# A change to a kernel

A Trainium2 kernel in Tile. Each change is traced through the code before it is run; then its result is given, and at the end why.

## The inputs

From the reference program:

~~~python
kernel_name = 'mk_conv_attn_hybrid_d4_conv_nchw256_e68af1'
~~~

The reference program's inputs, by name, type and shape:

~~~text
x: float32 [4, 256, 32, 32]
L0_conv_norm_g: float32 [256]
L0_conv_norm_b: float32 [256]
L0_conv_in_w: float32 [772, 256]
L0_conv_conv_w: float32 [512, 4]
L0_conv_conv_b: float32 [512]
L0_conv_dt_bias: float32 [4]
L0_conv_A_log: float32 [4]
L0_conv_Dp: float32 [4]
L0_conv_rms_w: float32 [256]
L0_conv_out_w: float32 [256, 256]
L0_conv_se1_w: float32 [64, 256]
L0_conv_se1_b: float32 [64]
L0_conv_se2_w: float32 [256, 64]
L0_conv_se2_b: float32 [256]
L1_conv_g_w: float32 [1, 256]
L1_conv_g_b: float32 [1]
L1_conv_theta_w: float32 [1, 256]
L1_conv_theta_b: float32 [1]
L1_conv_phi_w: float32 [1, 256]
L1_conv_phi_b: float32 [1]
L1_conv_w_w: float32 [256, 1]
L1_conv_w_b: float32 [256]
L1_conv_bn_gamma: float32 [256]
L1_conv_bn_beta: float32 [256]
L2_attn_Wq: float32 [256, 256]
L2_attn_bq: float32 [256]
L2_attn_Wk: float32 [256, 256]
L2_attn_bk: float32 [256]
L2_attn_Wv: float32 [256, 256]
L2_attn_bv: float32 [256]
L2_ffn_Wg: float32 [256, 8]
L2_ffn_bg: float32 [8]
L2_ffn_W1: float32 [8, 256, 1024]
L2_ffn_b1: float32 [8, 1024]
L2_ffn_W2: float32 [8, 1024, 256]
L2_ffn_b2: float32 [8, 256]
L3_attn_W_qk: float32 [2, 256, 256]
L3_attn_b_qk: float32 [2, 256]
L3_attn_W_v: float32 [256, 256]
L3_attn_b_v: float32 [256]
L3_attn_gamma: float32 [256]
L3_attn_beta: float32 [256]
L3_ffn_U_i: float32 [256, 256]
L3_ffn_V_i: float32 [256, 256]
L3_ffn_b_i: float32 [256]
L3_ffn_U_f: float32 [256, 256]
L3_ffn_V_f: float32 [256, 256]
L3_ffn_b_f: float32 [256]
L3_ffn_U_c: float32 [256, 256]
L3_ffn_V_c: float32 [256, 256]
L3_ffn_b_c: float32 [256]
L3_ffn_U_o: float32 [256, 256]
L3_ffn_V_o: float32 [256, 256]
L3_ffn_b_o: float32 [256]
~~~

## The kernel

This version passes the check below. Parts that the changes do not touch are left out, as marked.

~~~python
from contextlib import ExitStack
from types import SimpleNamespace
import concourse.bass as bass
import concourse.tile as tile
from concourse import mybir
from concourse._compat import with_exitstack
from concourse.masks import make_identity, make_lower_triangular, make_upper_triangular
F32 = mybir.dt.float32
BF16 = mybir.dt.bfloat16
I32 = mybir.dt.int32
AF = mybir.ActivationFunctionType
ALU = mybir.AluOpType
# ... lines 13 to 15 left out
P = 128
B = 4
L = 1024
T = B * L
D = 256
C = D // P
W = 512
NBLK = T // W
BPI = L // W
NT = T // P
TPI = L // P
TPB = W // P
EPS = 1e-5
NH = 4
HD = 64
NXBC = 4
DCONV = 4
NSE = 64
E = 8
HID = 1024
NHC = HID // P
TW = 256
SUB = TW // P
NE = NT - TPI
EARLY = (2 * NE * P - E * (TW - 1)) // TW
TILES = (2 * T + E * (TW - 1)) // TW - EARLY
FIRM = 2 * T // TW + E // 2 - EARLY
G = 16
AWAY = 1024.0
NMOE = C * HID + NHC * D + NHC + D
NG = 3
# ... lines 47 to 53 stand in the diff
ROWS = {
    "dt_bias": 4, "A_log": 4, "Dp": 4, "g_b": 1, "theta_b": 1, "phi_b": 1,
    "bv": 256, "bg": 8, "b_v": 256, "b_lstm": 768,
}
NCOL = sum(COLS.values())
NROW = sum(ROWS.values())
IN_ORDER = {
    mybir.EngineType.PE, mybir.EngineType.DVE, mybir.EngineType.Activation, mybir.EngineType.Pool
}
NW = {"w_l0": 260 + 512 + 256 + 64, "w_l2": 768 + 8, "w_l3": 768, "w_u": 768, "w_v": 768}
ZDT = D + NH
def _bc(ap, axis, n):
    a = ap.unsqueeze(axis)
    shape = list(a.shape)
    shape[axis] = n
    return a.to_broadcast(shape)
def _setup(s):
# ... lines 71 to 73 left out
    rows = s.const.tile([P, NROW], F32, name="rows")
    nc.scalar.dma_start(rows, s.d["rows"].to_broadcast([P, NROW]))
    s.col, s.row = {}, {}
    for held, sizes, src in ((s.col, COLS, cols), (s.row, ROWS, rows)):
        at = 0
        for name, n in sizes.items():
            held[name] = src[:, at : at + n]
            at += n
    s.ident = s.const.tile([P, P], F32, name="ident")
    make_identity(nc, s.ident)
    s.upper = s.const.tile([P, P], F32, name="upper")
    make_upper_triangular(nc, s.upper, diag=True)
    s.lower = s.const.tile([P, P], F32, name="lower")
    make_lower_triangular(nc, s.lower, diag=False)
# ... lines 88 to 92 left out
    s.power = s.const.tile([P, TPI], F32, name="power")
# ... lines 94 to 96 left out
    s.acc = s.dram.tile([T + P, D], F32, name="acc")
    zero = s.const.tile([P, D + 2], F32, name="zero")
    nc.gpsimd.memset(zero, 0.0)
    for v in (s.xn, s.acc):
# ... lines 101 to 113 left out
def _normalise(s, pool, dst, src, mv):
    _scaled(s, dst, src, mv, _rstd(s, pool, mv))
# ... lines 116 to 121 left out
def _scaled(s, dst, src, mv, rstd):
    for j in range(dst.shape[1]):
        s.nc.vector.tensor_scalar(
            dst[:, j, :], src[:, j, :], mv[:, j, 0:1], rstd[:, j : j + 1],
            ALU.subtract, ALU.mult,
        )
def _turn(s, p, src, k):
    for j in range(src.shape[1]):
        s.nc.tensor.transpose(p[:, j, :], src[:, j, bass.ts(k, P)], s.ident)
def _layer0_and_1(s):
    nc, tc = s.nc, s.tc
    off = DCONV - 1
    with ExitStack() as ctx:
        keep = ctx.enter_context(tc.tile_pool(name="l0_keep", bufs=1))
        w = keep.tile([P, C, NW["w_l0"]], F32, name="w_l0")
# ... lines 137 to 150 stand in the diff
            zs=[keep.tile([P, TPI, D], F32, name=f"zs{b}") for b in range(B)],
            dtr=keep.tile([P, NT, NH], F32, name="dtr"),
            ss=keep.tile([P, NT], F32, name="ss"),
# ... lines 154 to 178 stand in the diff
        one = ctx.enter_context(tc.tile_pool(name="proj_one", bufs=1))
        pool = ctx.enter_context(tc.tile_pool(name="proj", bufs=2))
        ps = ctx.enter_context(tc.tile_pool(name="proj_ps", bufs=3, space=PSUM))
        turner = one.tile([P, C, 3 + P], F32, name="turner")
        for k in range(C):
# ... lines 184 to 189 stand in the diff
            x = pool.tile([P, C, W], F32, name="x", bufs=3)
            for k in range(C):
                nc.sync.dma_start(x[:, k, :], s.d["x"][b, k * P : (k + 1) * P, t0 : t0 + W])
            for j in range(TPB):
                n = i * TPB + j
                p = ps.tile([P, C, 3 + P], F32, name="p_x", bufs=2)
                for k in range(C):
                    nc.tensor.matmul(
                        p[:, k, :], x[:, k, bass.ts(j, P)], turner[:, k, :], start=True, stop=True
                    )
                nc.scalar.copy(s.rows[:, n, :].rearrange("p (k q) -> p k q", k=C), p[:, :, 3:])
                nc.vector.tensor_copy(v.of_x[:, n], p[:, :, :3])
            at = slice(i * TPB, (i + 1) * TPB)
            held[i] = _moments(s, pool, lambda j: s.rows[:, i * TPB + j, :], TPB)
            un = pool.tile([P, TPB, D], F32, name="un")
            _normalise(s, pool, un, s.rows[:, at, :], held[i])
            nc.gpsimd.tensor_add(s.rows[:, at, :], s.rows[:, at, :], _bc(v.beta, 1, TPB))
            held[i] = un
        def turn(i):
            u = pool.tile([P, C, W], F32, name="u")
            for k in range(C):
                p = ps.tile([P, W], F32, name="p_w", bufs=4)
                _turn(s, p.rearrange("p (j t) -> p j t", t=P), held[i], k)
                nc.scalar.activation(
                    u[:, k, :], p, AF.Identity,
                    bias=s.col["norm_b"][:, k : k + 1], scale=s.col["norm_g"][:, k : k + 1],
                )
            held[i] = u
        def project(i):
            u = held.pop(i)
            b, t0 = divmod(i * W, L)
            for j in range(TPB):
                n = t0 // P + j
                p = ps.tile([P, ZDT], F32, name="p_z", bufs=2)
                for k in range(C):
                    nc.tensor.matmul(
                        p, u[:, k, bass.ts(j, P)], v.w_zdt[:, k, :], start=k == 0, stop=k == C - 1
                    )
                nc.scalar.activation(v.zs[b][:, n, :], p[:, :D], AF.Silu)
                nc.vector.tensor_add(v.dtr[:, b * TPI + n, :], p[:, D:], s.row["dt_bias"])
            for m in range(NXBC):
                p = ps.tile([P, W], F32, name="p_w", bufs=4)
                for k in range(C):
                    nc.tensor.matmul(
                        p, v.w_xbc[:, k, bass.ts(m, P)], u[:, k, :], start=k == 0, stop=k == C - 1
                    )
# ... lines 236 to 253 stand in the diff
        for i in range(NBLK):
            if i + 2 < NBLK:
                load(i + 2)
            if i + 1 < NBLK:
                turn(i + 1)
# ... lines 259 to 266 stand in the diff
    dt = keep.tile(shape, F32, name="dt")
    a = keep.tile(shape, F32, name="a")
    head = keep.tile(shape, F32, name="head")
    total = keep.tile(shape, F32, name="total")
    tail = keep.tile(shape, F32, name="tail")
    e = pool.tile(shape, F32, name="e", bufs=1)
    nc.vector.scalar_tensor_tensor(e, dtr, -1.0, dtr, ALU.mult, ALU.max)
    nc.scalar.activation(e, e, AF.Exp, scale=-1.0)
    e1 = pool.tile(shape, F32, name="e1", bufs=1)
    nc.vector.tensor_scalar_add(e1, e, 1.0)
    num = pool.tile(shape, F32, name="num", bufs=1)
    nc.scalar.activation(num, e1, AF.Ln)
    none = pool.tile(shape, F32, name="none", bufs=1)
    nc.vector.tensor_single_scalar(none, e1, 1.0, ALU.is_equal)
    nc.vector.tensor_add(num, num, none)
    den = pool.tile(shape, F32, name="den", bufs=1)
    nc.vector.scalar_tensor_tensor(den, e1, -1.0, none, ALU.add, ALU.add)
    nc.vector.reciprocal(den, den)
    nc.vector.tensor_mul(num, num, den)
    nc.vector.tensor_mul(num, num, e)
    nc.vector.scalar_tensor_tensor(dt, dtr, 0.0, num, ALU.max, ALU.add)
    na = pool.tile([P, NH], F32, name="na")
    nc.scalar.activation(na, s.row["A_log"], AF.Exp)
    nc.vector.scalar_tensor_tensor(a, dt, -1.0, _bc(na, 1, NT), ALU.mult, ALU.mult)
    flat = a.rearrange("p n h -> p (n h)")
    for mat, dst in ((s.upper, head), (s.ones, total), (s.lower, tail)):
        p = ps.tile([P, ZDT], F32, name="p_z", bufs=2)[:, : NT * NH]
        nc.tensor.matmul(p, mat, flat, start=True, stop=True)
# ... lines 295 to 360 stand in the diff
        for j in range(TPB):
            n = i * TPB + j
            nc.vector.tensor_scalar_mul(diag[:, j, :], s.ident, rstd[:, n : n + 1])
        for k in range(C):
            p = small(P, W)
            for j in range(TPB):
                nc.tensor.matmul(
                    p[:, bass.ts(j, P)], v.zs[b][:, i * TPB + j, bass.ts(k, P)], diag[:, j, :],
                    start=True, stop=True,
                )
            nc.scalar.activation(
                yT[:, k, bass.ts(i, W)], p, AF.Identity, accum_out=part[:, k, i : i + 1]
# ... lines 373 to 416 stand in the diff
        pool = ctx.enter_context(tc.tile_pool(name="l1", bufs=1))
        ps = ctx.enter_context(tc.tile_pool(name="l1_ps", bufs=1, space=PSUM))
        def new(name, *shape):
            return pool.tile([P, *shape], F32, name=name)
        w2, wg = new("w2", C), new("wg", C)
        nc.gpsimd.tensor_mul(w2, s.col["w_w"], s.col["w_w"])
        nc.gpsimd.tensor_mul(wg, s.col["w_w"], s.col["bn_gamma"])
        all3 = new("all3", NT, 3)
        nc.vector.tensor_add(all3, v.of_x[:, :, 0, :], v.of_x[:, :, 1, :])
        nc.vector.tensor_add(all3, all3, v.of_y)
        g = new("g", NT)
        nc.vector.tensor_scalar(g, all3[:, :, 2], s.row["g_b"], 1.0 / L, ALU.add, ALU.mult)
        prod = new("prod", NT)
        nc.vector.scalar_tensor_tensor(
            prod, all3[:, :, 1], s.row["phi_b"], g, ALU.add, ALU.mult
        )
        dot = new("dot", B)
        nc.vector.tensor_reduce(dot, prod.rearrange("p (b n) -> p b n", b=B), AX.X, ALU.add)
# ... lines 435 to 437 left out
        nc.vector.scalar_tensor_tensor(
            y.rearrange("p (b n) -> p b n", b=B),
            all3[:, :, 0].rearrange("p (b n) -> p b n", b=B), s.row["theta_b"],
            _bc(dots, 2, TPI), ALU.add, ALU.mult,
        )
        def total(name, values):
            p = ps.tile([P, 1], F32, name=name)
            nc.tensor.matmul(p, s.ones, values, start=True, stop=True)
            mean = new(f"{name}_mean", 1)
            nc.vector.tensor_scalar_mul(mean, p, 1.0 / T)
            return mean
        part = new("part", 1)
        nc.vector.tensor_reduce(part, y, AX.X, ALU.add)
        mean = total("sum", part)
        nc.vector.tensor_scalar(y, y, mean, None, ALU.subtract)
        square = new("square", NT)
        part2 = new("part2", 1)
        nc.vector.scalar_tensor_tensor(square, y, 1.0, y, ALU.mult, ALU.mult, accum_out=part2)
        var = total("sum2", part2)
        scale = new("scale", C)
        nc.vector.tensor_scalar(scale, w2, var, EPS, ALU.mult, ALU.add)
        nc.gpsimd.tensor_tensor(scale, scale, s.power[:, :C], ALU.pow)
        nc.gpsimd.tensor_mul(scale, scale, wg)
        p = ps.tile([P, D], F32, name="p_row")
        for k in range(C):
            diag = new(f"diag{k}", P)
            nc.vector.tensor_scalar_mul(diag, s.ident, scale[:, k : k + 1])
            nc.tensor.matmul(p[:, bass.ts(k, P)], s.ones, diag, start=True, stop=True)
        s.l1_row = s.const.tile([P, D], F32, name="l1_row")
        nc.vector.tensor_copy(s.l1_row, p)
def _layer2_attention(s):
# ... lines 469 to 472 left out
    scale = D**-0.5
    own = s.choice = ExitStack()
    mine = own.enter_context(tc.tile_pool(name="choice", bufs=2))
    one = own.enter_context(tc.tile_pool(name="choice_ps", bufs=1, space=PSUM))
    with ExitStack() as ctx:
        keep = ctx.enter_context(tc.tile_pool(name="l2_keep", bufs=1))
        pool = ctx.enter_context(tc.tile_pool(name="l2", bufs=2))
        ps = ctx.enter_context(tc.tile_pool(name="l2_ps", bufs=2, space=PSUM))
        def wide():
            return ps.tile([P, W], F32, name="p_w", bufs=3)
        def slim():
            return wide()[:, :D]
        def single():
            return one.tile([P, W], F32, name="p_one")
        m_qk = keep.tile([P, C, D], F32, name="m_qk")
        b_qk = keep.tile([P, C], F32, name="b_qk")
        for m in range(C):
            p = slim()
            for k in range(C):
                nc.tensor.matmul(
                    p, wq[:, k, bass.ts(m, P)], wk[:, k, :], start=k == 0, stop=k == C - 1
                )
            nc.scalar.copy(m_qk[:, m, :], p)
            p = slim()
            for k in range(C):
                nc.tensor.matmul(
                    p[:, :1], wk[:, k, bass.ts(m, P)], s.col["bq"][:, k : k + 1],
# ... lines 500 to 502 left out
        def front(b):
            v = SimpleNamespace(
                u=pool.tile([P, C, L], F32, name="u"), q=pool.tile([P, C, L], F32, name="q"),
                v=pool.tile([P, TPI, D], F32, name="v"),
            )
            un = {}
            def norm(i, parts=1):
                n = b * TPI + i * TPB
                un[i] = pool.tile([P, TPB, D], F32, name="un")
                for lo in range(0, TPB, TPB // parts):
                    at = slice(lo, lo + TPB // parts)
                    mine = s.rows[:, n + at.start : n + at.stop, :]
                    for j in range(TPB // parts):
                        m = n + lo + j
                        nc.vector.scalar_tensor_tensor(
                            mine[:, j, :], s.l1_row, s.l1_y[:, m : m + 1], mine[:, j, :],
                            ALU.mult, ALU.add,
                        )
                    mv = _moments(s, pool, lambda j: mine[:, j, :], TPB // parts)
                    _normalise(s, pool, un[i][:, at, :], mine, mv)
            def turn(i):
                for k in range(C):
                    p = wide()
                    _turn(s, p.rearrange("p (j t) -> p j t", t=P), un[i], k)
                    dst = v.u[:, k, bass.ts(i, W)]
                    if k % 2:
                        nc.vector.tensor_copy(dst, p)
                    else:
                        nc.scalar.copy(dst, p)
            def query(i):
                for m in range(C):
                    p = wide()
                    for k in range(C):
                        nc.tensor.matmul(
                            p, m_qk[:, k, bass.ts(m, P)], v.u[:, k, bass.ts(i, W)],
# ... lines 538 to 556 left out
        def give(first, last, pool=mine, wide=wide):
# ... lines 558 to 562 left out
            held = {}
            def moments(lo, hi):
                mine = s.rows[:, lo:hi, :]
# ... lines 566 to 606 left out
        def scores(g):
# ... lines 608 to 620 left out
            total = pool.tile([P, 1], F32, name="total", bufs=4)
            nc.scalar.activation(
                pr, p.rearrange("p h w -> p (h w)"), AF.Exp, bias=top, scale=scale,
                accum_out=total,
# ... lines 625 to 627 left out
        def turned(pr):
            prT = pool.tile([P, TPI, P], F32, name="prT")
            for h in range(BPI):
# ... lines 631 to 635 left out
                dst = prT[:, h * TPB : (h + 1) * TPB, :].rearrange("p n t -> p (n t)")
# ... lines 637 to 654 left out
        now, before = scores(0), None
# ... lines 656 to 679 left out
        s.last = [lambda f=f: f() for f in give(NT - TPB, NT, wide=single)]
# ... lines 681 to 685 left out
        ps = ctx.enter_context(tc.tile_pool(name="moe_ps", bufs=2, space=PSUM))
# ... lines 687 to 743 left out
def _of_picks(s, pool, name, values, n):
    nc, v = s.nc, s.plan
    small = pool.tile([P, E], BF16, name=f"{name}_e")
    nc.vector.tensor_copy(small, values)
    mine = pool.tile([P, 2 * n, E], BF16, name="mine", bufs=1)
# ... lines 749 to 834 left out
def _table(s, pool, p_t, tab):
# ... lines 836 to 841 left out
    for g in range(2 * n // G):
# ... lines 843 to 847 left out
        right = pool.tile([P, G, 2, h], BF16, name="right")
# ... lines 849 to 863 left out
    row = pool.tile([P, h], F32, name="row", bufs=1)
# ... lines 865 to 874 left out
    v.before = pool.tile([P, NT + 1, E], F32, name="before")
# ... lines 876 to 885 left out
            ("rows", [tiles * SUB], I32), ("second", [tiles * SUB, 2], F32),
# ... lines 887 to 902 left out
def _fetch(s, pool):
# ... lines 904 to 915 left out
    def rows(tab, i):
# ... lines 917 to 924 left out
    f.weights, f.rows, f.at = weights, rows, at
# ... lines 926 to 931 left out
def _expert_tiles(s, pool, ps, tiles, aside=None):
# ... lines 933 to 944 left out
    for i, (tab, number) in enumerate(tiles):
        wt, mine = f.held.pop(0), f.got.pop(0)
# ... lines 947 to 966 left out
        for j in range(SUB):
# ... lines 968 to 974 left out
            tc.keep_in_program_order(
                nc.vector.scalar_tensor_tensor(
                    gate[:, :2], mine[j][:, D:], 1.0, tab.second[:, n, :], ALU.mult, ALU.mult,
                    accum_out=gate[:, 2:],
# ... lines 979 to 987 left out
def _layer3_attention(s):
# ... lines 989 to 991 left out
    with ExitStack() as ctx:
        u, a, lam, b_q = s.u, s.a, s.lam, s.b_q
        keep = ctx.enter_context(tc.tile_pool(name="l3_keep", bufs=1))
# ... lines 995 to 999 left out
        with ExitStack() as body:
            pool = body.enter_context(tc.tile_pool(name="l3", bufs=2))
            ps = body.enter_context(tc.tile_pool(name="l3_ps", bufs=2, space=PSUM))
            def front(b):
                un = pool.tile([P, TPI, D], F32, name="un")
                mine = s.rows[:, b * TPI : (b + 1) * TPI, :]
                for i in range(BPI):
# ... lines 1007 to 1011 left out
                    for k in range(C):
                        p = ps.tile([P, W], F32, name="p_w")
                        _turn(s, p.rearrange("p (j t) -> p j t", t=P), un[:, at, :], k)
                        dst = u[:, k, b * L + i * W : b * L + (i + 1) * W]
# ... lines 1016 to 1020 left out
                total = pool.tile([P, C], F32, name="total")
                for m in range(C):
# ... lines 1023 to 1032 left out
                    nc.scalar.activation(
                        key[:, m, :], p.rearrange("p i w -> p (i w)"), AF.Exp, bias=top,
                        accum_out=total[:, m : m + 1],
# ... lines 1036 to 1038 left out
            def back(b, un, key, total):
                kt = pool.tile([P, TPI, D], F32, name="kt")
                for n in range(0, TPI, 2):
# ... lines 1042 to 1047 left out
                    dst = kt[:, n : n + 2, :].rearrange("p n d -> p (n d)")
# ... lines 1049 to 1072 left out
            for _ in range(4):
                nc.tensor.matmul(p[:, :D], s.ident, s.rows[:, 0, :], start=True, stop=True)
            held = front(0)
            for b in range(B):
                after = front(b + 1) if b + 1 < B else None
                back(*held)
                held = after
        pool = ctx.enter_context(tc.tile_pool(name="l3_bn", bufs=2))
        ps = ctx.enter_context(tc.tile_pool(name="l3_bn_ps", bufs=2, space=PSUM))
        with tc.manual_schedule(engines=IN_ORDER):
            _layer3_first(s, pool, ps, bn, wq, wqT)
def _layer3_first(s, pool, ps, bn, wq, wqT):
# ... lines 1085 to 1087 left out
    for m in range(C):
        p = ps.tile([P, W], F32, name="p_w")
        for k in range(C):
            nc.tensor.matmul(
                p.rearrange("p (b t) -> p b t", b=B), wqT[:, k, bass.ts(m, P)],
# ... lines 1093 to 1095 left out
        nc.scalar.activation(
            q[:, m].rearrange("p b t -> p (b t)"), p, AF.Identity,
            bias=s.col["b_q"][:, m : m + 1],
        )
    p = ps.tile([P, W], F32, name="p_w")
    for _ in range(3):
        nc.tensor.matmul(p, s.ident, u[:, 0, :W], start=True, stop=True)
# ... lines 1103 to 1105 left out
    scale = pool.tile([P, C], F32, name="bn_scale", bufs=1)
    nc.gpsimd.tensor_scalar_add(scale, mv[:, :, 1], EPS)
    nc.gpsimd.tensor_tensor(scale, scale, s.power[:, :C], ALU.pow)
    nc.gpsimd.tensor_mul(scale, scale, s.col["gamma"])
    def matrices(b, ms):
        def mm(p):
            for i, m in enumerate(ms):
                for k in range(C):
                    nc.tensor.matmul(
                        p[:, bass.ts(i, D)], wq[:, k, bass.ts(m, P)], lam[:, k, b, :],
                        start=k == 0, stop=k == C - 1,
                    )
        def out(p):
            nc.scalar.copy(
# ... lines 1120 to 1123 left out
    def bias(b):
# ... lines 1125 to 1129 left out
        def out(p):
            nc.scalar.copy(s.bias[:, b, :], p[:, :D])
        return mm, out
    mine = s.rows.rearrange("p (b i) d -> p i b d", b=B)[:, 0]
# ... lines 1134 to 1143 left out
    def scaled(b):
        for m in range(C):
            v = lam[:, m, b, :]
            nc.vector.tensor_scalar(
                v, v, mv[:, m, 0:1], scale[:, m : m + 1], ALU.subtract, ALU.mult
            )
            nc.scalar.activation(v, v, AF.Identity, bias=s.col["beta"][:, m : m + 1])
    def added(b):
        nc.vector.tensor_add(mine[:, b, :], mine[:, b, :], p_u[b // 2][:, b % 2, :])
        stats = pool.tile([P, nc.vector.BN_STATS_DIM], F32, name="stats", bufs=4)
        nc.vector.bn_stats(stats, mine[:, b, :])
        nc.vector.bn_aggr(moments[:, b, :], stats)
    def normalised(first, last):
        at = slice(first, last)
        _normalise(s, pool, un[:, at, :], mine[:, at, :], moments[:, at, :])
    def turned(first, last):
        for k in range(C):
            for b in range(first, last):
                nc.tensor.transpose(p_t[k][:, bass.ts(b, P)], un[:, b, bass.ts(k, P)], s.ident)
# ... lines 1163 to 1178 left out
    p_t += [ps.tile([P, W], F32, name="p_w") for _ in range(C)]
    turned(0, B // 2)
    other()
    turned(B // 2, B)
    for k in range(C):
        dst = s.u3_first[:, k, :].rearrange("p (g b t) -> p b g t", b=B, t=SG)
        src = p_t[k].rearrange("p (b g t) -> p b g t", b=B, t=SG)
        if k % 2:
            nc.vector.tensor_copy(dst, src)
        else:
            nc.scalar.copy(dst, src)
    s.rest = [matrices(B - 1, list(range(C)))] + [bias(b) for b in range(B)]
def _lstm_constants(s, pool):
    nc = s.nc
    s.w_u, s.w_v = (pool.tile([P, C, NW[n]], F32, name=n) for n in ("w_u", "w_v"))
    for n, w in (("w_u", s.w_u), ("w_v", s.w_v)):
# ... lines 1195 to 1201 stand in the diff
    for j in range(NJ):
        at = slice(32 * j, 32 * (j + 1))
        nc.scalar.copy(s.gate_bias[at, :], s.row["b_lstm"][at, j * Q : (j + 1) * Q])
    s.top = pool.tile([P, P], F32, name="top_row")
    nc.vector.tensor_copy(s.top, s.ident[:, 0:1].to_broadcast([P, P]))
    s.pick = pool.tile([P, SG, NJ, 32], F32, name="pick")
    nc.gpsimd.memset(s.pick, 0.0)
    for t in range(SG):
        nc.vector.tensor_copy(
            s.pick[:, t, :, :B],
            s.ident.rearrange("p (j b t) -> p j b t", j=NJ, t=SG)[:, :, :, t],
        )
def _layer3_lstm(s):
    nc, tc = s.nc, s.tc
    w_u, w_v, bias, pick = s.w_u, s.w_v, s.gate_bias, s.pick
    S = C * B
    Q = NG * C * 32
    with ExitStack() as ctx:
        hp = ctx.enter_context(tc.tile_pool(name="lstm_h", bufs=1))
        pool = ctx.enter_context(tc.tile_pool(name="lstm", bufs=3))
        ps = ctx.enter_context(tc.tile_pool(name="lstm_ps", bufs=1, space=PSUM))
        hs = hp.tile([P, L, S], F32, name="hs")
        hv = hs.rearrange("p l (c b) -> p l c b", b=B)
        parts = [slice(g * C * 32, (g + 1) * C * 32) for g in range(NG)]
        pre = [
            [ps.tile([P, W], F32, name=f"pre{i}{g}")[:, : C * 32] for g in range(NG)]
# ... lines 1228 to 1234 left out
        def aside():
            return ps.tile([P, W], F32, name="p_a")
        u3 = {0: s.u3_first}
        def applied(i):
            u3[i] = pool.tile([P, C, W], F32, name="u3", bufs=2)
            by_group = u3[i].rearrange("p c (g b t) -> p c b g t", b=B, t=SG)
            steps = []
            for b in range(B):
                n = b * TPI + i
                v = SimpleNamespace()
                def product(h, k, b=b, n=n, v=v):
                    if h == 0 and k == 0:
                        v.p = ps.tile([P, W], F32, name="p_u")[:, :D]
                        v.mv = pool.tile([P, 2], F32, name="mv")
                        v.stats = pool.tile([P, C, nc.vector.BN_STATS_DIM], F32, name="stats")
                    nc.tensor.matmul(
                        v.p[:, bass.ts(h, P)], s.u[:, k, bass.ts(n, P)] if k < C else s.top,
                        s.a[:, k, b, bass.ts(h, P)] if k < C else s.bias[:, b, bass.ts(h, P)],
                        start=k == 0, stop=k == C,
                    )
                def add(h, n=n, v=v):
                    mine = s.rows[:, n, bass.ts(h, P)]
                    nc.vector.tensor_add(mine, mine, v.p[:, bass.ts(h, P)])
                def stats(h, n=n, v=v):
                    nc.vector.bn_stats(v.stats[:, h, :], s.rows[:, n, bass.ts(h, P)])
# ... lines 1260 to 1266 left out
                def norm(n=n, v=v):
                    v.un = pool.tile([P, D], F32, name="un")
                    nc.scalar.activation(
                        v.un, s.rows[:, n, :], AF.Identity, bias=v.mv[:, 0:1], scale=v.rstd
                    )
                def turn(k, v=v):
                    v.t = aside()[:, :P]
                    nc.tensor.transpose(v.t, v.un[:, bass.ts(k, P)], s.ident)
                def out(k, b=b, v=v):
                    nc.scalar.copy(
# ... lines 1277 to 1280 left out
                steps += [(None, None, f(g, h)) for g in (add, stats) for h in range(2)]
# ... lines 1282 to 1285 left out
        def inputs(i, now=False):
            xg[i] = pool.tile([P, Q], F32, name="xg", bufs=4)
            p = aside()[:, :Q]
            def mm(k):
                for j in range(NJ):
                    nc.tensor.matmul(
                        p[32 * j : 32 * (j + 1), :],
                        u3[i * SG // P][:, k, bass.ts(i % (P // SG), 32)],
                        w_u[:, k, j * Q : (j + 1) * Q], start=k == 0, stop=k == C - 1,
                    )
            def out():
                nc.scalar.copy(xg[i], p)
                nc.gpsimd.tensor_add(xg[i], xg[i], bias)
            if now:
                for k in range(C):
                    mm(k)
                nc.vector.tensor_add(xg[i], p, bias)
            return mm, out
        def residual(i):
            held = {}
            part = pool.tile([P, C, B, P], F32, name="part", bufs=2)
            def mm(c, b):
                held[c, b] = aside()[:, :P]
                nc.tensor.transpose(
                    held[c, b], s.rows[:, b * TPI + i, bass.ts(c, P)], s.ident
                )
            def out(c, b):
                nc.scalar.copy(part[:, c, b, :], held[c, b])
            def store(c, b, last):
                dst, h = part[:, c, b, :], hv[:, bass.ts(i, P), c, b]
                if last:
                    nc.vector.scalar_tensor_tensor(dst, h, 0.5, dst, ALU.mult, ALU.add)
                else:
                    half = pool.tile([P, P], F32, name="half")
                    nc.gpsimd.tensor_scalar_mul(half, h, 0.5)
                    nc.gpsimd.tensor_add(dst, dst, half)
                nc.sync.dma_start(s.out[b, c * P : (c + 1) * P, bass.ts(i, P)], part[:, c, b, :])
# ... lines 1323 to 1335 left out
        def begun():
            held = {}
# ... lines 1338 to 1348 left out
        for t in range(L):
# ... lines 1350 to 1359 left out
            elif i + 2 < L // SG and r in (1, 2):
# ... lines 1361 to 1379 left out
            if t + 1 < L:
# ... lines 1381 to 1383 left out
            col = pool.tile([P, 2 * C, 32], F32, name="col")
            for g in range(2):
                nc.vector.transpose(
                    col[:, g * C : (g + 1) * C, :].rearrange("p n r -> p (n r)"), pre[t % 2][g]
                )
            nc.scalar.activation(
# ... lines 1390 to 1392 left out
                col[:, :, :B], AF.Tanh,
            )
            row = pool.tile([P, C * 32], F32, name="row")
            nc.scalar.activation(row, pre[t % 2][2], AF.Tanh)
            scan = pool.tile([P, 3 * S], F32, name="scan")
            nc.vector.tensor_tensor_scan(
                scan, z[:, 0 : 3 * S], z[:, 26 : 26 + 3 * S], 0.0, ALU.mult, ALU.add
# ... lines 1400 to 1402 left out
            nc.scalar.activation(tc_, cell, AF.Tanh)
# ... lines 1404 to 1406 left out
            nc.vector.transpose(gate.rearrange("p n r -> p (n r)"), row)
            h = hs[:, t, :]
            nc.vector.scalar_tensor_tensor(
                h.rearrange("p (k b) -> p k b", k=C), gate[:, :, :B], 1.0,
                tc_.rearrange("p (k b) -> p k b", k=C), ALU.add, ALU.mult,
            )
            if t + 1 < L:
                nc.vector.scalar_tensor_tensor(
                    tri[(t + 1) % 2][:, 28:52:3], h, 0.5, cell, ALU.mult, ALU.mult
# ... lines 1416 to 1420 left out
            if stores and (t % 8 == 0 or t + 1 == L):
                for f, c, b in stores if t + 1 == L else [stores.pop(0)]:
                    f(c, b, t + 1 == L)
@with_exitstack
def conv_attn_hybrid_kernel(ctx: ExitStack, tc: tile.TileContext, d: dict, out: bass.AP):
    s = SimpleNamespace(tc=tc, nc=tc.nc, d=d, out=out)
    s.const = ctx.enter_context(tc.tile_pool(name="const", bufs=1))
    s.dram = ctx.enter_context(tc.tile_pool(name="dram", bufs=1, space=DRAM))
    rows = ExitStack()
    pool = rows.enter_context(tc.tile_pool(name="rows", bufs=1, side="right"))
    s.rows = pool.tile([P, NT, D], F32, name="rows")
    _setup(s)
    _layer0_and_1(s)
    s.wpool = ctx.enter_context(tc.tile_pool(name="weights", bufs=1))
    with tc.tile_pool(name="plan", bufs=1) as plan, tc.tile_pool(name="moe_in", bufs=1) as first:
# ... lines 1436 to 1440 left out
        rows.close()
        lstm = ctx.enter_context(tc.tile_pool(name="lstm_const", bufs=1, side="right"))
        _layer2_experts(s, lambda: _lstm_constants(s, lstm))
    pool = ctx.enter_context(tc.tile_pool(name="rows", bufs=1))
    s.rows = pool.tile([P, NT, D], F32, name="rows")
    first = [slice(n, n + TPB // 2) for n in range(0, TPI, TPB // 2)]
    for at in first + [slice(n, n + TPB) for n in range(TPI, NT, TPB)]:
        tc.nc.sync.dma_start(
            s.rows[:, at, :],
            s.acc[at.start * P : at.stop * P, :].rearrange("(j p) d -> p j d", p=P),
        )
    with tc.tile_pool(name="l3_u", bufs=1) as pool:
        s.u = pool.tile([P, C, T], F32, name="u")
        s.a = pool.tile([P, C, B, D], F32, name="a")
        s.bias = pool.tile([P, B, D], F32, name="bias")
        s.lam = pool.tile([P, C, B, D], F32, name="lam")
        s.b_q = pool.tile([P, C, P], F32, name="b_q")
        s.u3_first = pool.tile([P, C, W], F32, name="u3_first")
        _layer3_attention(s)
        _layer3_lstm(s)
def _layout(inputs):
    import numpy as np
    i = {k: np.asarray(v) for k, v in inputs.items()}
    l0, l1, l2 = (
        {k[len(p) :]: v for k, v in i.items() if k.startswith(p)}
        for p in ("L0_conv_", "L1_conv_", "L2_attn_")
    )
    moe, l3, lstm = (
        {k[len(p) :]: v for k, v in i.items() if k.startswith(p)}
        for p in ("L2_ffn_", "L3_attn_", "L3_ffn_")
    )
    def chunks(v):
        return v.reshape(-1, P).T
    def gates(name):
        v = np.stack([lstm[f"{name}_{g}"].reshape(-1, C, NJ, 32) for g in ("c", "i", "o")])
        return v.transpose(1, 3, 0, 2, 4).reshape(v.shape[1], -1)
    se1_b = np.zeros((P, 1), l0["se1_b"].dtype)
    se1_b[:NSE, 0] = l0["se1_b"]
    cols = {
# ... lines 1480 to 1485 stand in the diff
    }
    rows = {
        **{k: l0[k] for k in ("dt_bias", "A_log", "Dp")},
        **{k: l1[k] for k in ("g_b", "theta_b", "phi_b")},
        "bv": l2["bv"], "bg": moe["bg"], "b_v": l3["b_v"],
        "b_lstm": gates("b")[0],
    }
    in_w = l0["in_w"].T
    arrays = {
        "x": i["x"].reshape(B, D, L),
        "cols": np.concatenate([cols[k] for k in COLS], 1),
        "rows": np.concatenate([rows[k] for k in ROWS])[None],
        "w_l0": np.concatenate(
            [in_w[:, :D], in_w[:, D + 512 :], in_w[:, D : D + 512], l0["out_w"].T, l0["se1_w"].T], 1
# ... lines 1500 to 1506 stand in the diff
            [
                moe["W1"].reshape(E, C, P, HID).transpose(0, 2, 1, 3).reshape(E * P, -1),
                moe["W2"].reshape(E, NHC, P, D).transpose(0, 2, 1, 3).reshape(E * P, -1),
                moe["b1"].reshape(E, NHC, P).transpose(0, 2, 1).reshape(E * P, -1),
                np.repeat(moe["b2"], P, axis=0),
            ],
            1,
        ),
        "w_l3": np.concatenate([l3["W_qk"][0].T, l3["W_qk"][1], l3["W_v"]], 1),
        "w_q": l3["W_qk"][0],
        "w_u": gates("U"),
        "w_v": gates("V"),
    }
    return {k: np.ascontiguousarray(v) for k, v in arrays.items()}
def kernel(**inputs):
# ... lines 1522 to 1530 left out
    out = nc.dram_tensor("out_0_dram", (B, D, L), F32, kind="ExternalOutput").ap()
# ... lines 1532 to 1534 left out
    return r.results[0]["out_0_dram"].reshape(B, D, 32, 32)
~~~

## The check

Each version is built for the chip and then run in the instruction-level simulator with its race detector on. The run must end, and the outputs must be finite and agree with the reference within bounds. A version can fail by a data race, a semaphore race, a deadlock, NaN or inf, wrong values, a read of memory that it has not written, or a refusal by the build. The simulator fills memory that was never written with NaN and refuses most reads of bytes that still belong to an earlier tile. Tile gives a tile its slot at its first write; tiles of one tag take their slots in the order in which the code first writes them, while other ready work may be reordered; a deadlock over slots is found when the kernel is built.

## Change 1, to the kernel above

~~~diff
--- before.py
+++ after.py
@@ -47,7 +47,7 @@
 NJ = 4
 SG = 8
 COLS = {
-    "norm_g": 2, "norm_b": 2, "conv_w": 16, "conv_b": 4, "rms_w": 2, "se1_b": 1,
+    "norm_g": 2, "norm_b": 2, "conv_w": 16, "conv_b": 4, "rms_w": 2, "se1_b": 1, "se2_b": 2,
     "g_w": 2, "theta_w": 2, "phi_w": 2, "w_w": 2, "bn_gamma": 2,
     "bq": 2, "b_q": 2, "gamma": 2, "beta": 2,
 }
@@ -137,14 +137,16 @@
         nc.scalar.dma_start(w, s.d["w_l0"].rearrange("(k p) n -> p k n", p=P))
         se2 = keep.tile([NSE, D], F32, name="se2")
         nc.scalar.dma_start(se2, s.d["w_se2"])
-        wide = keep.tile([P, 5, D], F32, name="wide")
+        wide = keep.tile([P, 2, D], F32, name="wide")
         nc.scalar.dma_start(
-            wide.rearrange("p i d -> p (i d)"), s.d["wide"].to_broadcast([P, 5 * D])
+            wide.rearrange("p i d -> p (i d)"), s.d["wide"].to_broadcast([P, 2 * D])
         )
         v = SimpleNamespace(
             w_zdt=w[:, :, :ZDT], w_xbc=w[:, :, ZDT : ZDT + 512], w_out=w[:, :, 772:1028],
             w_se1=w[:, :, 1028:1092], se2=se2, se2_b=wide[:, 0, :], beta=wide[:, 1, :],
-            three=wide[:, 2:, :],
+            out_t=keep.tile([P, C, D], F32, name="out_t"),
+            w_in=keep.tile([P, C, NSE], F32, name="w_in"),
+            three=keep.tile([P, C, 3], F32, name="three"),
             of_x=keep.tile([P, NT, C, 3], F32, name="of_x"),
             of_y=keep.tile([P, NT, 3], F32, name="of_y"),
             xbc=[keep.tile([P, NXBC, off + L], F32, name=f"xbc{b}") for b in range(B)],
@@ -154,25 +156,35 @@
         )
         for x in v.xbc:
             nc.gpsimd.memset(x[:, :, :off], 0.0)
-        for k in range(C):
-            nc.vector.tensor_scalar_mul(
-                v.w_out[:, k, :], v.w_out[:, k, :], s.col["rms_w"][:, k : k + 1]
-            )
-        _project(s, v, keep)
-        v.dt, v.decay, v.total, v.tail = v.decays
-        with ExitStack() as body:
+        with tc.tile_pool(name="conv", bufs=2, side="right") as conv, ExitStack() as body:
+            _project(s, v, keep, conv)
+            v.dt, v.decay, v.total, v.tail = v.decays
             pools = SimpleNamespace(
                 scan=body.enter_context(tc.tile_pool(name="ssm", bufs=2)),
                 out=body.enter_context(tc.tile_pool(name="out", bufs=2)),
                 ps=body.enter_context(tc.tile_pool(name="ssm_ps", bufs=2, space=PSUM)),
             )
+            held = {}
             for b in range(B):
-                _scan(s, v, pools, b)
-                if b > 0:
-                    _out(s, v, pools, b - 1)
-            _out(s, v, pools, B - 1)
+                for c in range(TPI):
+                    _scan(s, v, pools, b, c)
+                    if b == 0 and c % 2 == 0:
+                        _convolve_last(s, v, pools, conv, c // 2)
+                    if b == 0 and c == TPI - 1:
+                        _out_weights(s, v, pools)
+                    if b > 0 and c == 1:
+                        held = _attention(s, v, pools, b - 1)
+                    if b > 0 and c >= TPI // 2:
+                        n = 1 if b == B - 1 else 2
+                        for j in range(n * (c - TPI // 2), n * (c - TPI // 2 + 1)):
+                            _out(s, v, pools, b - 1, j, held, "p_o")
+            last = _attention(s, v, pools, B - 1)
+            for j in range(TPI // 2, TPI):
+                _out(s, v, pools, B - 2, j, held, "ptr")
+            for j in range(TPI):
+                _out(s, v, pools, B - 1, j, last, "ptr")
         _layer1(s, v)
-def _project(s, v, keep):
+def _project(s, v, keep, conv):
     nc, tc = s.nc, s.tc
     off = DCONV - 1
     with ExitStack() as ctx:
@@ -184,6 +196,8 @@
             nc.vector.tensor_copy(turner[:, k, 3:], s.ident)
             for j, name in enumerate(("theta_w", "phi_w", "g_w")):
                 nc.vector.tensor_copy(turner[:, k, j : j + 1], s.col[name][:, k : k + 1])
+        for j, name in enumerate(("theta_w", "phi_w", "g_w")):
+            nc.gpsimd.tensor_copy(v.three[:, :, j], s.col[name])
         held = {}
         def load(i):
             b, t0 = divmod(i * W, L)
@@ -236,18 +250,8 @@
                 nc.scalar.copy(v.xbc[b][:, m, off + t0 : off + t0 + W], p)
         def convolve(b):
             for m in range(NXBC):
-                x = v.xbc[b][:, m, :]
-                acc = pool.tile([P, L], F32, name="acc")
-                tap = s.col["conv_w"][:, m * DCONV : (m + 1) * DCONV]
-                nc.scalar.activation(
-                    acc, x[:, off:], AF.Identity,
-                    bias=s.col["conv_b"][:, m : m + 1], scale=tap[:, off:],
-                )
-                for j in range(off):
-                    nc.vector.scalar_tensor_tensor(
-                        acc, x[:, j : j + L], tap[:, j : j + 1], acc, ALU.mult, ALU.add
-                    )
-                nc.scalar.activation(x[:, off:], acc, AF.Silu)
+                acc = _convolution(s, v, conv, b, m, s.col["conv_w"], s.col["conv_b"])
+                nc.scalar.activation(v.xbc[b][:, m, off:], acc, AF.Silu)
         load(0)
         load(1)
         turn(0)
@@ -259,8 +263,33 @@
             project(i)
             if i == NBLK - 1:
                 v.decays = _decays(s, keep, pool, ps, v.dtr)
-            if i % BPI == BPI - 1:
+            if i % BPI == BPI - 1 and i + 1 < NBLK:
                 convolve(i // BPI)
+def _convolution(s, v, conv, b, m, w, bias):
+    nc = s.nc
+    off = DCONV - 1
+    x = v.xbc[b][:, m, :]
+    acc = conv.tile([P, L], F32, name="acc")
+    tap = w[:, m * DCONV : (m + 1) * DCONV]
+    nc.scalar.activation(
+        acc, x[:, off:], AF.Identity, bias=bias[:, m : m + 1], scale=tap[:, off:]
+    )
+    for j in range(off):
+        nc.vector.scalar_tensor_tensor(
+            acc, x[:, j : j + L], tap[:, j : j + 1], acc, ALU.mult, ALU.add
+        )
+    return acc
+def _convolve_last(s, v, pools, conv, m):
+    nc = s.nc
+    if m == 0:
+        v.half_w = pools.out.tile([P, NXBC * DCONV], F32, name="half_w", bufs=1)
+        v.half_b = pools.out.tile([P, NXBC], F32, name="half_b", bufs=1)
+        nc.gpsimd.tensor_scalar_mul(v.half_w, s.col["conv_w"], 0.5)
+        nc.gpsimd.tensor_scalar_mul(v.half_b, s.col["conv_b"], 0.5)
+    acc = _convolution(s, v, conv, B - 1, m, v.half_w, v.half_b)
+    dst = v.xbc[B - 1][:, m, DCONV - 1 :]
+    nc.scalar.activation(dst, acc, AF.Tanh)
+    nc.vector.scalar_tensor_tensor(dst, dst, 1.0, acc, ALU.add, ALU.mult)
 def _decays(s, keep, pool, ps, dtr):
     nc, tc = s.nc, s.tc
     shape = [P, NT, NH]
@@ -295,66 +324,86 @@
         nc.scalar.activation(dst.rearrange("p n h -> p (n h)"), p, AF.Exp)
     nc.vector.tensor_mul(tail, tail, dt)
     return dt, (a, head), total, tail
-def _scan(s, v, pools, b):
+def _scan(s, v, pools, b, c):
     nc, pool, ps = s.nc, pools.scan, pools.ps
     (a, head), xbc, zs = v.decay, v.xbc[b], v.zs[b]
     off = DCONV - 1
-    state = pool.tile([P, NH, HD], F32, name="state")
-    for c in range(TPI):
-        n = b * TPI + c
-        t = slice(off + c * P, off + (c + 1) * P)
-        bT, cT = xbc[:, 2, t], xbc[:, 3, t]
-        ptr = ps.tile([P, 4, P], F32, name="ptr")
-        for m in range(3):
-            nc.tensor.transpose(ptr[:, m, :], xbc[:, m, t], s.ident)
-        nc.tensor.matmul(ptr[:, 3, :], bT, cT, start=True, stop=True)
-        xb = pool.tile([P, 3, P], F32, name="xb")
-        nc.scalar.copy(xb, ptr[:, :3, :])
-        gm = pool.tile([P, P], F32, name="gm")
-        nc.vector.tensor_mul(gm, ptr[:, 3, :], s.upper)
-        xh = xb[:, :2, :].rearrange("p c (h d) -> p (c h) d", d=HD)
-        au = pool.tile([P, NH, P], F32, name="au")
-        for h in range(NH):
-            nc.scalar.mul(au[:, h, :], s.upper, a[:, n, h : h + 1])
-        pd = ps.tile([P, NH, P], F32, name="pd", bufs=1)
-        nc.tensor.matmul(pd, s.lower, au, start=True, stop=True)
-        m_h = pool.tile([P, NH, P], F32, name="m_h")
-        nc.scalar.activation(m_h, pd, AF.Exp)
-        nc.vector.tensor_mul(m_h, m_h, _bc(gm, 1, NH))
-        xdt = pool.tile([P, NH, HD], F32, name="xdt")
-        nc.gpsimd.tensor_mul(xdt, xh, _bc(v.dt[:, n, :], 2, HD))
-        py = ps.tile([P, NH, HD], F32, name="py", bufs=1)
-        for h in range(NH):
-            nc.tensor.matmul(py[:, h, :], m_h[:, h, :], xdt[:, h, :], start=True, stop=True)
-        y = pool.tile([P, NH, HD], F32, name="y")
-        nc.gpsimd.tensor_mul(y, xh, _bc(s.row["Dp"], 2, HD))
-        nc.vector.tensor_add(y, y, py)
-        xw = pool.tile([P, NH, HD], F32, name="xw")
-        nc.gpsimd.tensor_mul(xw, xh, _bc(v.tail[:, n, :], 2, HD))
-        pst = ps.tile([P, 2, NH, HD], F32, name="pst")
+    if c == 0:
+        v.state = pool.tile([P, NH, HD], F32, name="state")
+    state = v.state
+    n = b * TPI + c
+    t = slice(off + c * P, off + (c + 1) * P)
+    bT, cT = xbc[:, 2, t], xbc[:, 3, t]
+    ptr = ps.tile([P, 4, P], F32, name="ptr")
+    for m in range(3):
+        nc.tensor.transpose(ptr[:, m, :], xbc[:, m, t], s.ident)
+    nc.tensor.matmul(ptr[:, 3, :], bT, cT, start=True, stop=True)
+    xb = pool.tile([P, 3, P], F32, name="xb")
+    nc.scalar.copy(xb, ptr[:, :3, :])
+    gm = pool.tile([P, P], F32, name="gm")
+    nc.vector.tensor_mul(gm, ptr[:, 3, :], s.upper)
+    xh = xb[:, :2, :].rearrange("p c (h d) -> p (c h) d", d=HD)
+    au = pool.tile([P, NH, P], F32, name="au")
+    for h in range(NH):
+        nc.scalar.mul(au[:, h, :], s.upper, a[:, n, h : h + 1])
+    pd = ps.tile([P, NH, P], F32, name="pd", bufs=1)
+    nc.tensor.matmul(pd, s.lower, au, start=True, stop=True)
+    m_h = pool.tile([P, NH, P], F32, name="m_h")
+    nc.scalar.activation(m_h, pd, AF.Exp)
+    nc.vector.tensor_mul(m_h, m_h, _bc(gm, 1, NH))
+    xdt = pool.tile([P, NH, HD], F32, name="xdt")
+    nc.gpsimd.tensor_mul(xdt, xh, _bc(v.dt[:, n, :], 2, HD))
+    py = ps.tile([P, NH, HD], F32, name="py", bufs=1)
+    for h in range(NH):
+        nc.tensor.matmul(py[:, h, :], m_h[:, h, :], xdt[:, h, :], start=True, stop=True)
+    y = pool.tile([P, NH, HD], F32, name="y")
+    nc.gpsimd.tensor_mul(y, xh, _bc(s.row["Dp"], 2, HD))
+    nc.vector.tensor_add(y, y, py)
+    xw = pool.tile([P, NH, HD], F32, name="xw")
+    nc.gpsimd.tensor_mul(xw, xh, _bc(v.tail[:, n, :], 2, HD))
+    pst = ps.tile([P, 2, NH, HD], F32, name="pst")
+    if c > 0:
+        nc.tensor.matmul(pst[:, 0], cT, state, start=True, stop=True)
+        y_in = pool.tile([P, NH, HD], F32, name="y_in")
+        nc.vector.tensor_mul(y_in, pst[:, 0], _bc(head[:, n, :], 2, HD))
+        nc.vector.tensor_add(y, y, y_in)
+    if c < TPI - 1:
+        nc.tensor.matmul(pst[:, 1], xb[:, 2, :], xw, start=True, stop=True)
         if c > 0:
-            nc.tensor.matmul(pst[:, 0], cT, state, start=True, stop=True)
-            y_in = pool.tile([P, NH, HD], F32, name="y_in")
-            nc.vector.tensor_mul(y_in, pst[:, 0], _bc(head[:, n, :], 2, HD))
-            nc.vector.tensor_add(y, y, y_in)
-        if c < TPI - 1:
-            nc.tensor.matmul(pst[:, 1], xb[:, 2, :], xw, start=True, stop=True)
-            if c > 0:
-                nc.vector.tensor_mul(state, state, _bc(v.total[:, n, :], 2, HD))
-                nc.vector.tensor_add(state, state, pst[:, 1])
-            else:
-                nc.vector.tensor_copy(state, pst[:, 1])
-        nc.vector.tensor_mul(zs[:, c, :], zs[:, c, :], y.rearrange("p h d -> p (h d)"))
-        sq = pool.tile([P, D], F32, name="sq")
-        nc.scalar.activation(sq, zs[:, c, :], AF.Square, accum_out=v.ss[:, n : n + 1])
-def _out(s, v, pools, b):
+            nc.vector.tensor_mul(state, state, _bc(v.total[:, n, :], 2, HD))
+            nc.vector.tensor_add(state, state, pst[:, 1])
+        else:
+            nc.vector.tensor_copy(state, pst[:, 1])
+    nc.vector.tensor_mul(zs[:, c, :], zs[:, c, :], y.rearrange("p h d -> p (h d)"))
+    sq = pool.tile([P, D], F32, name="sq")
+    nc.scalar.activation(sq, zs[:, c, :], AF.Square, accum_out=v.ss[:, n : n + 1])
+def _out_weights(s, v, pools):
+    nc, pool, ps = s.nc, pools.out, pools.ps
+    for k in range(C):
+        nc.vector.tensor_scalar_mul(
+            v.w_out[:, k, :], v.w_out[:, k, :], s.col["rms_w"][:, k : k + 1]
+        )
+    for m in range(C):
+        p = ps.tile([P, W], F32, name="p_o")
+        for k in range(C):
+            nc.tensor.transpose(p[:, bass.ts(k, P)], v.w_out[:, k, bass.ts(m, P)], s.ident)
+        nc.scalar.copy(v.out_t[:, m, :], p[:, :D])
+    p = ps.tile([P, W], F32, name="p_o")
+    for m in range(C):
+        for k in range(C):
+            nc.tensor.matmul(
+                p[:, bass.ts(m, NSE)], v.out_t[:, k, bass.ts(m, P)], v.w_se1[:, k, :],
+                start=k == 0, stop=k == C - 1,
+            )
+    nc.scalar.copy(v.w_in.rearrange("p m n -> p (m n)"), p[:, : C * NSE])
+def _attention(s, v, pools, b):
     nc, pool, ps = s.nc, pools.out, pools.ps
     def small(*shape):
         return ps.tile([P, W], F32, name="p_o")[: shape[0], : shape[1]]
     rstd = pool.tile([P, TPI], F32, name="rstd")
     nc.gpsimd.tensor_scalar(rstd, v.ss[:, bass.ts(b, TPI)], 1.0 / D, EPS, ALU.mult, ALU.add)
     nc.gpsimd.tensor_tensor(rstd, rstd, s.power, ALU.pow)
-    yT = pool.tile([P, C, L], F32, name="yT", bufs=1)
+    yT = v.xbc[b][:, :C, DCONV - 1 :]
     part = pool.tile([P, C, BPI], F32, name="part")
     for i in range(BPI):
         diag = pool.tile([P, TPB, P], F32, name="diag")
@@ -373,44 +422,46 @@
             )
     pooled = pool.tile([P, C], F32, name="pooled")
     nc.vector.tensor_reduce(pooled, part, AX.X, ALU.add)
-    p = small(P, C)
+    p = small(NSE, 1)
+    for k in range(C):
+        nc.tensor.matmul(p, v.w_in[:, k, :], pooled[:, k : k + 1], start=k == 0, stop=k == C - 1)
+    hdn = pool.tile([NSE, P], F32, name="hdn")
+    nc.scalar.activation(
+        hdn, p.to_broadcast([NSE, P]), AF.Relu, bias=s.col["se1_b"][:NSE], scale=1.0 / L
+    )
+    p = small(P, D + C)
+    nc.tensor.matmul(p[:, :D], hdn, v.se2, start=True, stop=True)
+    for k in range(C):
+        nc.tensor.matmul(
+            p[:, D + k : D + k + 1], v.se2[:, bass.ts(k, P)], hdn[:, :1], start=True, stop=True
+        )
+    att = pool.tile([P, D + C], F32, name="att")
+    nc.vector.tensor_add(att[:, :D], p[:, :D], v.se2_b)
+    nc.vector.tensor_add(att[:, D:], p[:, D:], s.col["se2_b"])
+    nc.scalar.activation(att, att, AF.Tanh, scale=0.5)
+    nc.vector.tensor_scalar(att, att, 0.5, 0.5, ALU.mult, ALU.add)
+    mine = pool.tile([P, C, 3], F32, name="mine")
+    nc.vector.tensor_mul(mine, v.three, _bc(att[:, D:], 2, 3))
+    p = small(P, C * 3)
     for m in range(C):
         for k in range(C):
             nc.tensor.matmul(
-                p[:, m : m + 1], v.w_out[:, k, bass.ts(m, P)], pooled[:, k : k + 1],
+                p[:, 3 * m : 3 * (m + 1)], v.out_t[:, k, bass.ts(m, P)], mine[:, k, :],
                 start=k == 0, stop=k == C - 1,
             )
-    mean = pool.tile([P, C], F32, name="mean")
-    nc.vector.tensor_scalar_mul(mean, p, 1.0 / L)
-    p = small(NSE, 1)
+    w = pool.tile([P, C, D + 3], F32, name="w_att")
+    nc.vector.tensor_mul(w[:, :, :D], v.w_out, _bc(att[:, :D], 1, C))
+    nc.scalar.copy(w[:, :, D:], p.rearrange("p (m i) -> p m i", i=3))
+    return yT, w
+def _out(s, v, pools, b, j, held, tag):
+    nc = s.nc
+    yT, w = held
+    n = b * TPI + j
+    p = pools.ps.tile([P, W], F32, name="p_y", tag=tag)[:, : D + 3]
     for k in range(C):
-        nc.tensor.matmul(p, v.w_se1[:, k, :], mean[:, k : k + 1], start=k == 0, stop=k == C - 1)
-    hdn = pool.tile([NSE, P], F32, name="hdn")
-    nc.scalar.activation(hdn, p.to_broadcast([NSE, P]), AF.Relu, bias=s.col["se1_b"][:NSE])
-    p = small(P, D)
-    nc.tensor.matmul(p, hdn, v.se2, start=True, stop=True)
-    att = pool.tile([P, D], F32, name="att")
-    nc.vector.tensor_add(att, p, v.se2_b)
-    nc.scalar.activation(att, att, AF.Tanh, scale=0.5)
-    nc.vector.tensor_scalar(att, att, 0.5, 0.5, ALU.mult, ALU.add)
-    w = pool.tile([P, C, D + 3], F32, name="w_att")
-    nc.vector.tensor_mul(w[:, :, :D], v.w_out, _bc(att, 1, C))
-    for k in range(C):
-        for j in range(3):
-            junk = pool.tile([P, D], F32, name="junk")
-            nc.vector.scalar_tensor_tensor(
-                junk, w[:, k, :D], 1.0, v.three[:, j, :], ALU.mult, ALU.mult,
-                accum_out=w[:, k, D + j : D + j + 1],
-            )
-    for j in range(TPI):
-        n = b * TPI + j
-        p = small(P, D + 3)
-        for k in range(C):
-            nc.tensor.matmul(
-                p, yT[:, k, bass.ts(j, P)], w[:, k, :], start=k == 0, stop=k == C - 1
-            )
-        nc.vector.tensor_add(s.rows[:, n, :], s.rows[:, n, :], p[:, :D])
-        nc.scalar.copy(v.of_y[:, n, :], p[:, D:])
+        nc.tensor.matmul(p, yT[:, k, bass.ts(j, P)], w[:, k, :], start=k == 0, stop=k == C - 1)
+    nc.vector.tensor_add(s.rows[:, n, :], s.rows[:, n, :], p[:, :D])
+    nc.scalar.copy(v.of_y[:, n, :], p[:, D:])
 def _layer1(s, v):
     nc, tc = s.nc, s.tc
     with ExitStack() as ctx:
@@ -1195,7 +1246,7 @@
         nc.scalar.dma_start(w, s.d[n].rearrange("(k p) n -> p k n", p=P))
     for v in (s.w_u, s.w_v, s.row["b_lstm"].unsqueeze(1)):
         io = v.rearrange("p k (j g q) -> p (k j) g q", j=NJ, g=NG)[:, :, 1:, :]
-        nc.vector.tensor_scalar_mul(io, io, 0.5)
+        s.tc.keep_in_program_order(nc.vector.tensor_scalar_mul(io, io, 0.5))
     nc.vector.tensor_scalar_mul(s.w_v, s.w_v, 0.5)
     Q = NG * C * 32
     s.gate_bias = pool.tile([P, Q], F32, name="gate_bias")
@@ -1480,6 +1531,7 @@
         **{k: chunks(l0[k]) for k in ("norm_g", "norm_b", "conv_b", "rms_w")},
         "conv_w": l0["conv_w"].reshape(NXBC, P, DCONV).transpose(1, 0, 2).reshape(P, -1),
         "se1_b": se1_b,
+        "se2_b": chunks(l0["se2_b"]),
         **{k: chunks(l1[k]) for k in ("g_w", "theta_w", "phi_w", "w_w", "bn_gamma")},
         "bq": chunks(l2["bq"]), "b_q": chunks(l3["b_qk"][0]),
         **{k: chunks(l3[k]) for k in ("gamma", "beta")},
@@ -1500,7 +1552,7 @@
         ),
         "w_se2": l0["se2_w"].T,
         "wide": np.concatenate(
-            [l0["se2_b"]] + [l1[k].reshape(-1) for k in ("bn_beta", "theta_w", "phi_w", "g_w")]
+            [l0["se2_b"], l1["bn_beta"]]
         )[None],
         "w_l2": np.concatenate([l2["Wq"], l2["Wk"], l2["Wv"].T, moe["Wg"]], 1),
         "moe": np.concatenate(
~~~

### Trace

**1. The hunks, in order.**
- `COLS` gains `"se2_b": 2`, and `_layout` gains `chunks(l0["se2_b"])`.
- `wide` shrinks from 5 to 2 rows. New keep tiles are `out_t` [P,2,256], `w_in` [P,2,64] and `three` [P,2,3].
- The `rms_w` scaling moves to `_out_weights`. A pool `conv` (bufs 2, right side) spans `_project` and the scan. The loop runs per (b, c) and interleaves `_convolve_last`, `_out_weights`, `_attention` and `_out`.
- GpSimd copies fill `v.three`.
- `acc` moves to `conv`. Batch 3's convolution is deferred and computes Silu through Tanh.
- `_scan` handles one chunk, with the state held in `v.state`.
- `yT` becomes a view of `xbc[b][:, :2, 3:]`.
- `_attention` gets new matmuls. `p_y` uses tag `"p_o"` or `"ptr"`.
- One LSTM multiply is wrapped in `keep_in_program_order`.
- The host `wide` holds `se2_b` and `bn_beta`.

**2. Columns.** `cols` is concatenated by `for k in COLS`, so the new key lands where `_setup` slices it. 256 values give [128,2], with `[p,k] = se2_b[128k+p]`. `wide` is 512 values, matching `2 * D`, provided `bn_beta` is one-dimensional. It lost its `reshape(-1)`, but it is a per-channel vector and `ROWS` vectors are concatenated the same way.

**3. `three`.** `v.three[:, :, j]` is [P,2] with a step of 3 elements, and the source `s.col[name]` is [P,2]. Both are in SBUF, which GpSimd may access. All three j are written before the read in `_attention`.

**4. Deferred convolution.** NBLK=8 and BPI=2. `convolve` ran at i=1,3,5,7, and now i=7 fails `i + 1 < NBLK`. Batch 3 is covered at b=0, c=0,2,4,6, giving m=0..3. The halved weights and bias are written at m=0 and give acc = x/2. Then `(tanh(acc)+1)*acc` = x·(1+tanh(x/2))/2 = x·sigmoid(x), which is Silu.

Does Tanh overwrite the raw input early? `dst` is written from `acc`, which depends on all four tap reads of `x`, so the data chain closes it. The first scan of batch 3 comes at b=3, well after m=3.

**5. The order of the `w_out` scaling.** `_out_weights` runs once, at b=0, c=7. Its readers are the transposes inside it and `_attention`, first called at b=1, c=1. Both come after the scaling in program order, on the one tracked tile `w`.

**6. The algebra of `out_t` and `w_in`.**
- `w_out[p,k,o]` = Wout[128k+p, o].
- Transposing `w_out[:, k, ts(m)]` into `p[:, ts(k)]` gives `out_t[q,m,i]` = Wout[i, 128m+q]. The copy reads `p[:, :256]`, and both halves are written.
- `w_in` block m has lhsT `out_t[:, k, ts(m)]` (partition o in chunk k, column i in chunk m) and rhs `w_se1[:, k, :]`. The sum over o is (Wout·Wse1)[i, n].
- The hidden layer is Σ_i w_in[i,n]·pooled[i], scaled by `1/L` before the bias, which equals the old `mean` path.

Do two groups in one bank clash? The Trainium skill, "PSUM — Partial Sum Buffer", states that a starting matmul clears the bank's written bits but not its data. Group m=0 (k=0,1, columns 0–63) finishes before m=1 starts, so nothing accumulates onto cleared bits.

**7. The attention column.** `p` is [128,258] fp32, 1032 bytes, inside one bank. Column D+k uses lhsT `se2[:, ts(k)]` [64,128] and rhs `hdn[:, :1]` [64,1]. Both start at partition 0, as the wide matmul does, so all three use the same row tile. The result is att[128k+q] on partition q, and `s.col["se2_b"]` has that layout.

The old extra column was Σ_o Wout[i,o]·att[o]·three_j[o]. Now `mine[q,k,j]` = three_j·att at o=128k+q, and the matmul with `out_t[:, k, ts(m)]` sums over o. The groups occupy columns 0–2 and then 3–5, in sequence. The copy's `p (m i) -> p m i` matches `w[:, :, D:]`. ScalarE reads PSUM, and each VectorE add has a single PSUM input.

**8. `yT` inside `xbc[b]`.** `_attention(b-1)` runs at c=1 of batch b, after all eight scans of b-1 have read `xbc[b-1]`. `_attention(3)` follows scan (3,7). The writes `yT[:, k, ts(i, W)]` cover k=0,1 and i=0,1, which is all 1024 columns at offset 3, ending at 1027 = `off + L`. The offset is 12 bytes, aligned for fp32. Each batch has its own tile, so the readers in `_out` see no later overwrite.

**9. Coverage of `_out`.**
- b=1: n=2; c=4 gives j=0,1, and c=7 gives j=6,7. Batch 0 is complete, and b=2 does the same for batch 1.
- b=3: n=1; c=4..7 give j=0..3 of batch 2, and the tail loop `range(4, 8)` adds j=4..7 with `held`, which still refers to batch 2.
- `last` serves j=0..7 of batch 3.

All 32 tiles are added once, and all of `of_y` is written.

**10. Slots.** `w_att` takes the pool's 2 bufs. Batch 0's is released at (1,7), before batch 2's is written at (3,1). Batch 2's stays live past `_attention(3)`, whose tile needs the other slot. That slot held batch 1's tile, released at (2,7), so two live tiles fit two slots. `state` is written at c=0 and last read at c=7.

Every `p_o` tile is consumed before the next but one is written. For example, the 258-column `p` is read into `att` before the 6-column `p`. The tail's `ptr`-tagged tiles come after the last scan's `ptr` in write order, and each is freed by its own add and copy. No tile waits on a reader that needs a later slot.

**11. PSUM banks.** `ptr` takes 2, `pd` 1, `py` 1, `pst` 2 and `p_o` 2, for a total of 8. `p_y` reuses existing tags, and [P,512] fp32 is 2 KiB, equal to [P,4,128]. The `proj_ps` pool closes when `_project` returns, before `ssm_ps` opens. In `_out`, VectorE and ScalarE read the same bank of one tile, and Tile serialises same-bank pairs of engines within a tensor.

**12. SBUF.** `wide` loses 3 KiB, and the new keep tiles add about 2.5 KiB. In the projection phase `acc` (2×4 KiB) only changes pool. In the scan phase `conv` adds 8 KiB, while `yT` (8 KiB) and `junk` (2 KiB) go. Both phases end up no larger than before. `conv` opens on the right above `rows`, and it closes after `body` and before `rows`.

**13. `keep_in_program_order`.** It wraps a VectorE instruction handle, the form also used in `_expert_tiles`. The data dependence on the following `w_v` multiply is unchanged. Its exact scheduling rule is not among the printed lines.

**14. Removed blocks.** The removed `mean`, `junk` and `yT` tiles carried only their own dependencies, and no later reader names them.

**15. Weighing.** No fault was found in indices, algebra, slots or banks. The riskiest new access is the overwrite of `xbc[b]` by `yT`. It is closed by `if b > 0 and c == 1: held = _attention(s, v, pools, b - 1)` and, for batch 3, by `last = _attention(s, v, pools, B - 1)` behind the loop, which place the write after every scan read of that tracked tile. Next is the pair of live `w_att` tiles, which fit `bufs=2`. The forecast is a pass.

Verdict before the run: it passes the check (chance of passing: 80 in 100).

### Result

The version passed the check.

## Why change 1 passed

A near version read memory that it had not written, or went out of bounds:

~~~text
RuntimeError: Attempt to read data for sbuf tensor of_y_114 (id: 23) accessed memory that's partially uninitialized
~~~

From that version to this one:

~~~diff
--- before.py
+++ after.py
@@ -175,8 +175,10 @@
                     if b > 0 and c == 1:
                         held = _attention(s, v, pools, b - 1)
-                    if b > 0 and c > 1:
-                        _out(s, v, pools, b - 1, c - 2, held, "p_o")
+                    if b > 0 and c >= TPI // 2:
+                        n = 1 if b == B - 1 else 2
+                        for j in range(n * (c - TPI // 2), n * (c - TPI // 2 + 1)):
+                            _out(s, v, pools, b - 1, j, held, "p_o")
             last = _attention(s, v, pools, B - 1)
-            for j in range(TPI - 2, TPI):
+            for j in range(TPI // 2, TPI):
                 _out(s, v, pools, B - 2, j, held, "ptr")
             for j in range(TPI):
@@ -1245,5 +1247,5 @@
     for v in (s.w_u, s.w_v, s.row["b_lstm"].unsqueeze(1)):
         io = v.rearrange("p k (j g q) -> p (k j) g q", j=NJ, g=NG)[:, :, 1:, :]
-        nc.vector.tensor_scalar_mul(io, io, 0.5)
+        s.tc.keep_in_program_order(nc.vector.tensor_scalar_mul(io, io, 0.5))
     nc.vector.tensor_scalar_mul(s.w_v, s.w_v, 0.5)
     Q = NG * C * 32
~~~

The tightest place is the spreading of `_out` over the scan loop. `_out` is the only printed writer of `of_y` (`nc.scalar.copy(v.of_y[:, n, :], p[:, D:])`), and `_layer1` reads it whole in `nc.vector.tensor_add(all3, all3, v.of_y)`. So all 32 values of `n` must be visited. The rule comes from the code and the message: a VectorE read of unwritten SBUF bytes is refused.

The near version ran `_out(s, v, pools, b - 1, c - 2, held, "p_o")` for c=2..7, which gives j=0..5. Its tail `range(TPI - 2, TPI)` added j=6,7 for batch 2 alone. Batches 0 and 1 never got j=6,7, so n=6, 7, 14 and 15 of `of_y` stayed unwritten. That matches the message on `of_y_114`; the read is likely the `all3` add, which the message does not name. Those four `s.rows` tiles also missed their output term, so a chip would give wrong values (not run).

The passing version has `n = 1 if b == B - 1 else 2`. At b=1 and b=2, c=4..7 gives j=0..7. At b=3 it gives j=0..3, and `range(TPI // 2, TPI)` adds j=4..7 of batch 2. `last` covers the eight tiles of batch 3. The total is 8+8+8+8 = 32, each once.

The trace in hindsight. Step 9 decided it: its count of j per batch is the coverage that the near version lacked.

Step 12 holds in "Both phases end up no larger than before." Keep changes by −3072 + 2048 + 512 + 24 = −488 bytes. In the scan phase `conv` adds 8192, `yT` and `junk` free 10240, and the new `out` tiles that step 12 left uncounted are small (`half_w` 64 bytes, `half_b` 16, `mine` 2×24, `att` 2×8 more), so the phase does shrink.

Step 2 made its count depend on `bn_beta` being one-dimensional, which the printed inputs show (`float32 [256]`), and step 13 left the scheduling rule open; the pass does not show that rule, only that the wrapped multiply did no harm in this build and simulator run.

To carry over. When an inner loop over tiles is lifted out of a function and spread over another loop's trips plus a tail, list the (batch, tile) pairs for every batch. Check that each appears once before any whole-tile read of what that function writes.
